# A change to a kernel

A Trainium2 kernel in raw Bass. Each change is traced through the code before it is run; then its result is given, and at the end why.

## The inputs

From the reference program:

~~~python
kernel_name = 'mk_flamingo_gated_d1_seqx_r4_356c52'
~~~

The reference program's inputs, by name, type and shape:

~~~text
x: float32 [32, 128, 512]
ctx_2048: float32 [32, 128, 512]
g_xattn: float32 [1]
g_ffn: float32 [1]
L0_xattn_q_w: float32 [512, 512]
L0_xattn_q_b: float32 [512]
L0_xattn_k_w: float32 [512, 512]
L0_xattn_k_b: float32 [512]
L0_xattn_v_w: float32 [512, 512]
L0_xattn_v_b: float32 [512]
L0_xattn_k_img_w: float32 [512, 512]
L0_xattn_k_img_b: float32 [512]
L0_xattn_v_img_w: float32 [512, 512]
L0_xattn_v_img_b: float32 [512]
L0_xattn_o_w: float32 [512, 512]
L0_xattn_o_b: float32 [512]
L0_xattn_norm_q_w: float32 [512]
L0_xattn_norm_k_w: float32 [512]
L0_xattn_norm_k_img_w: float32 [512]
L0_ffn_W_fc: float32 [2048, 512]
L0_ffn_W_proj: float32 [512, 2048]
~~~

## The kernel

This version passes the check below. Parts that the changes do not touch are left out, as marked.

~~~python
from contextlib import ExitStack
import concourse.bass as bass
from concourse import mybir
F32 = mybir.dt.float32
F16 = mybir.dt.float16
BF16 = mybir.dt.bfloat16
ALU = mybir.AluOpType
ACT = mybir.ActivationFunctionType
AX = mybir.AxisListType
P = 128
LN_EPS = 1e-5
QK_EPS = 1e-6
# ... lines 13 to 24 left out
def gated_cross_attention_kernel(nc, x, ctx_t, gains, wq_t, wk_t, wv_t, wo_t, q_b, k_b, o_b, norm_q, norm_k, v_b,
                                 w_fc_t, w_proj_t, out):
    NT = x.shape[0]
    D = x.shape[2]
    C = D // P
    HID = w_fc_t.shape[2]
    M = HID // P
    HD = 32
    H = D // HD
    J = 4
    NG = NT // J
    R = 2 * P
    UP = 4
    LAG = 4
    NU = HID * D // (P * 512)
    HALVES = 11
    TD = 3
    TABS = 4
    TAHEAD = 3
    PR = 3
    assert C == 4 and M == 4 * UP and H == 16 and NT % J == 0
    stack = ExitStack()
    with stack:
        def sb(name, shape, dt=F32):
            return stack.enter_context(nc.sbuf_tensor(name, shape, dt))
        def sem(name):
            return stack.enter_context(nc.semaphore(name))
        def sems(name, n):
            return [sem(f"{name}{i}") for i in range(n)]
        score_pair = stack.enter_context(nc.psum_tensor("score_pair", [P, 1024], F32))
        score_ps = [score_pair[:, 0:512], score_pair[:, 512:1024]]
        score_ps += [stack.enter_context(nc.psum_tensor(f"score_ps{i}", [P, 512], F32)) for i in (2, 3)]
        k_ps, q_ps, v_ps = score_ps[0:3]
        up_pair = stack.enter_context(nc.psum_tensor("up_pair", [P, 1024], F32))
        up_ps, up_b = up_pair[:, 0:512], up_pair[:, 512:1024]
        mix_pair = stack.enter_context(nc.psum_tensor("mix_pair", [P, 1024], F32))
        mix_ps, tr_a = mix_pair[:, 0:512], mix_pair[:, 512:1024]
        o_ps = tr_a
        fc_ps = mix_ps[:, 512 - 8 * NU:512]
        pv_ps = [bank[:, 0:8 * (HD + 1)].rearrange("p (b u d) -> p b u d", b=2, d=HD + 1) for bank in (mix_ps, tr_a)]
# ... lines 65 to 76 left out
        w_hi = [sb(f"w{n}_hi", [P, C, D], F16) for n in "qkvo"]
        w_lo = [sb(f"w{n}_lo", [P, C, D], F16) for n in "qkvo"]
# ... lines 79 to 83 left out
        w2 = sb("w2", [P, M, D], BF16)
        qb_sb = sb("qb_sb", [P, D])
        kb_sb = sb("kb_sb", [P, D])
        qk_norm = sb("qk_norm", [P, D])
        o_const = sb("o_const", [P, D])
# ... lines 89 to 103 left out
        x_sb = [sb(f"x_sb{i}", [P, D]) for i in range(4)]
        ctx_sb = [sb(f"ctx_sb{i}", [P, D]) for i in range(2)]
# ... lines 106 to 109 left out
        xn = sb("xn", [P, D])
        x_rows = sb("x_rows", [P, 2, D], F16)
        xt = sb("xt", [P, 2, D], F16)
# ... lines 113 to 121 left out
        ct_hi = sb("ct_hi", [P, D], F16)
        ct_lo = sb("ct_lo", [P, D], F16)
        q_raw = sb("q_raw", [P, D])
        k_raw = sb("k_raw", [P, D])
        square_out = sb("square_out", [P, D], BF16)
# ... lines 127 to 132 left out
        k_weighted = sb("k_weighted", [P, D])
        q_rows = sb("q_rows", [P, 2, D], F16)
        k_rows = sb("k_rows", [P, 2, D], F16)
        qt = sb("qt", [P, 2, D], F16)
        kt = sb("kt", [P, 2, D], F16)
# ... lines 138 to 147 left out
        at_rows = sb("at_rows", [P, 2, D], F16)
        at = sb("at", [P, 2, D], F16)
        at_hi, at_lo = at[:, 0, :], at[:, 1, :]
        x1 = [sb(f"x1_{j}", [P, D]) for j in range(LAG)]
# ... lines 152 to 155 left out
        x1n = sb("x1n", [P, D])
        x1_rows = sb("x1_rows", [P, 2, D], F16)
# ... lines 158 to 163 left out
        h_gain = sb("h_gain", [P, 2])
        out_sb = [sb(f"out_sb{i}", [P, D]) for i in range(2)]
        big = sb("big", [P, 4 * C * 512])
        stage = [big[:, s * 2048:(s + 1) * 2048] for s in range(4)]
        ht_hi, ht_lo = ([big[:, o + 4096 * i:o + 4096 * i + 2048].bitcast(F16) for i in range(2)] for o in (0, 2048))
        abs_w = [sb(f"abs_w{i}", [P, 1024], BF16) for i in range(TABS)]
        t_scale = [out_sb[0][:, :].bitcast(BF16), sb("t_scale1", [P, 1024], BF16), out_sb[1][:, :].bitcast(BF16)]
        pv_lo = t_scale[1][:, :].bitcast(F32).rearrange("p (i b u d) -> p i b u d", i=2, b=2, u=4)
        hh_parts = abs_w[0][:, 0:3 * R].rearrange("p (n r) -> p n r", n=3)
        vb_wide = x1[0][:, :].rearrange("p (c k) -> p c k", c=C)
        ob_in = x1[1]
        nk_in = x1[2]
# ... lines 176 to 196 left out
        out_free = sems("out_free", 2)
# ... lines 198 to 225 left out
        up_done, relu_ready, hhi_ready, h_ready, hlo_ready, hh_ready, hsum_ready = (
            sem(n) for n in ("up_done", "relu_ready", "hhi_ready", "h_ready", "hlo_ready", "hh_ready", "hsum_ready"))
        hms_ready, hrms_ready, hgain_ready = (sem(n) for n in ("hms_ready", "hrms_ready", "hgain_ready"))
        hss_done = sem("hss_done")
        ones_b_ready, hpart_ready = sem("ones_b_ready"), sems("hpart_ready", 4)
        down_done, out_ready = (sem(n) for n in ("down_done", "out_ready"))
# ... lines 232 to 235 left out
        def piece(t, f):
            return UP * t - 2 * UP + f
# ... lines 238 to 241 left out
        def ternary_place(p):
            if p < NU // 2:
                return w1[:, p // 2, p % 2 * 1024:(p % 2 + 1) * 1024]
            return w2[:, 2 * p - NU:2 * p - NU + 2, :].rearrange("p m d -> p (m d)")
# ... lines 246 to 248 left out
        def _(sp):
            def load_x(t, b):
                need(sp, x1_ready, t - 3)
                sp.dma_start(x_sb[b][:, :], x[bass.ds(t, 1), :, :]).then_inc(x_in[b], 16)
            def load_context(t, par):
                if t == 2:
                    sp.wait_ge(ctx_part_ready, 1)
                    sp.wait_ge(k_done, 1)
                    sp.wait_ge(v_done, 1)
                need(sp, clo_ready, t - 2)
                sp.dma_start(ctx_sb[par][:, :], ctx_t[bass.ds(t, 1), :, :]).then_inc(ctx_in[par], 16)
            def load_weight(s, w):
                sp.dma_start(stage[s], w).then_inc(stage_in[s], 16)
            def load_small(dst, src, done):
                sp.dma_start(dst[:, :], src).then_inc(done, 16)
            def load_ternary(b):
                if b < 4:
                    sp.wait_ge(w_lo_ready[b], 1)
                    sp.wait_ge((q_done, k_done, v_done, wov_done)[b], 1)
                else:
                    sp.wait_ge(abs_ready, 2 * (b - 2) + 2)
                    sp.wait_ge(sign_ready, 2 * (b - 2) + 2)
                s = ternary_stage(b)[0]
                src = w_fc_t[:, b, :] if b < 4 else w_proj_t[:, (b - 4) * 4:(b - 3) * 4, :]
                sp.dma_start(stage[s], src).then_inc(stage_in[s], 16)
            def chunks(tile):
                return tile[:, :, :].rearrange("p s (c n) -> p (s c) n", c=C)
            def flat(rows):
                return rows[:, :, :].rearrange("p s d -> p (s d)")
            def transpose_x(t):
                sp.wait_ge(xlo_ready, t)
                sp.wait_ge(q_done, t)
                sp.dma_start_transpose(chunks(xt), flat(x_rows)).then_inc(xt_in, 16)
            def transpose_q(t):
                sp.wait_ge(qlo_ready, t + 1)
                need(sp, s_done, t)
                sp.dma_start_transpose(chunks(qt), flat(q_rows)).then_inc(qt_in, 16)
            def transpose_k(t):
                sp.wait_ge(klo_ready, t + 1)
                need(sp, s_done, t)
                sp.dma_start_transpose(chunks(kt), flat(k_rows)).then_inc(kt_in, 16)
            def transpose_x1(t):
                sp.wait_ge(flo_ready, t + 1)
                need(sp, up_done, 2 * UP * (t // 2 - 1))
                sp.dma_start_transpose(ft[t // 2 % 2][:, :, t % 2 * P:(t % 2 + 1) * P], flat(x1_rows)).then_inc(ft_in, 16)
            def transpose_p(t, b):
                n = 4 * t + b
                sp.wait_ge(plo_ready, n + 1)
                if b == 0:
                    need(sp, alo_ready, t)
                else:
                    need(sp, pv_done, n - 3)
                sp.dma_start_transpose(chunks(pt[b]), flat(p_rows[n % PR])).then_inc(pt_in[b], 16)
            def transpose_at(t):
                sp.wait_ge(alo_ready, t + 1)
                need(sp, o_done, t)
                sp.dma_start_transpose(chunks(at), flat(at_rows)).then_inc(at_in, 16)
# ... lines 306 to 311 stand in the diff
                    transpose_p(t, b)
                transpose_x1(t - 1)
                store(NT - LAG - 2, (NT - 2) % LAG)
                transpose_at(t)
                store(NT - LAG - 1, (NT - 1) % LAG)
                transpose_x1(t)
            def slot(t):
                s = t - 1
                if t < NT:
                    transpose_p(t, 0)
                    transpose_p(t, 1)
                    transpose_p(t, 2)
                if t + 3 < NT:
                    load_context(t + 3, (t + 3) % 2)
                if t < NT:
                    transpose_p(t, 3)
                if t + 1 < NT:
                    transpose_k(t + 1)
                    transpose_q(t + 1)
                if t < NT:
                    transpose_at(t)
                if t + 3 < NT:
                    load_x(t + 3, (t + 3) % 4)
                if t + 2 < NT:
                    transpose_x(t + 2)
                if s >= 0 and t >= 3:
                    transpose_x1(s)
                if s >= LAG:
                    store(s - LAG, s % LAG)
            load_x(0, 0)
            load_context(0, 0)
            load_weight(0, wq_t)
            load_x(1, 1)
# ... lines 345 to 401 left out
            load_x(6, 2)
            transpose_p(3, 2)
            transpose_p(3, 3)
            load_ternary(7)
            transpose_k(4)
            transpose_q(4)
            transpose_at(3)
            transpose_p(4, 0)
            transpose_x(5)
            transpose_x1(2)
            transpose_p(4, 1)
            load_context(7, 1)
            transpose_p(4, 2)
            transpose_p(4, 3)
            load_context(6, 0)
            transpose_q(5)
            transpose_at(4)
            transpose_k(5)
            load_x(7, 3)
            transpose_x1(3)
            transpose_x(6)
            transpose_p(5, 0)
            transpose_p(5, 1)
            transpose_p(5, 2)
            transpose_p(5, 3)
            transpose_k(6)
            transpose_q(6)
            transpose_at(5)
            load_x(8, 0)
            transpose_x1(4)
            store(0, 0)
            load_context(8, 0)
            transpose_x(7)
# ... lines 435 to 444 stand in the diff
                pe.wait_ge(consts_ready, 5)
                pe.wait_ge(xn_ready, 1)
                for c in range(C):
                    last = nc.tensor.transpose(tr_a[:, c * P:(c + 1) * P], xn[:, c * P:(c + 1) * P], ident[:, :])
                last.then_inc(xt_done, 1)
            def project(dst, hi, lo, w, done):
                for c in range(C):
                    col = slice(c * P, (c + 1) * P)
                    nc.tensor.matmul(dst[:, :], hi[:, col], w_hi[w][:, c, :], start=(c == 0), stop=False)
                    nc.tensor.matmul(dst[:, :], hi[:, col], w_lo[w][:, c, :], start=False, stop=False)
                    last = nc.tensor.matmul(dst[:, :], lo[:, col], w_hi[w][:, c, :], start=False, stop=(c == C - 1))
                last.then_inc(done, 1)
            def project_first(dst, rows, w, done):
                pe.wait_ge(stage_in[w], 16)
                for c in range(C):
                    last = nc.tensor.matmul(dst[:, :], rows[:, c * P:(c + 1) * P], stage[w][:, c * D:(c + 1) * D],
                                            start=(c == 0), stop=(c == C - 1))
                last.then_inc(done, 1)
            def first_query():
                pe.wait_ge(xt_first_ready, 1)
                project_first(q_ps, xt_first, 0, q_done)
            def first_key():
                pe.wait_ge(ctx_in[0], 16)
                project_first(k_ps, ctx_sb[0], 1, k_done)
            def first_value():
                pe.wait_ge(ctx_in[0], 16)
                project_first(v_ps, ctx_sb[0], 2, v_done)
            def spread(dst, column, done, eye=ident):
                nc.tensor.matmul(dst[:, 0:P], column.to_broadcast([P, P]), eye[:, :], start=True, stop=True).then_inc(done, 1)
            def ffn_up(g, j, f, dst, banks=2):
                t, i, n = J * g + j, (j // 2 + 1) % 2, UP * (j % 2) + f
                if n == 0:
                    pe.wait_ge(ft_in, 16 * t)
                need(pe, relu_ready, piece(t, f) - banks + 1)
                if piece(t, f) == 0:
                    pe.wait_ge(tern_ready, NU // 2)
                    pe.wait_ge(raw_ready, HALVES)
                if t == J and f == 0:
                    pe.wait_ge(tscale_ready, 2 * NU)
                if f == 1 and j % 2 == 0 and g < NG:
                    need(pe, hms_ready, pairs_before(g, j))
                for u in range(2):
                    m = 2 * n + u
                    half = slice(u * R, (u + 1) * R)
                    for c in range(C):
                        w = w1[:, c, m * P:(m + 1) * P]
# ... lines 491 to 497 stand in the diff
                for m in blocks:
                    if t % 2 == 0 and m % 2 == 0:
                        pe.wait_ge(hlo_ready, UP * (t - t % 2) + m // 2 + 1)
# ... lines 501 to 508 stand in the diff
                pe.wait_ge(hsum_ready, 2 * UP * (t // 2 + 1))
                pe.wait_ge(relu_ready, UP * (t + 2))
                for i in range(2):
                    nc.tensor.matmul(up_ps[:, i:i + 1], hh_sum[:, i * P:(i + 1) * P], ones_col[:, :], start=True,
                                     stop=True).then_inc(hss_done, 1)
            def square_sums_split(t):
                if t == 2:
                    pe.wait_ge(ones_b_ready, 1)
                pe.wait_ge(hpart_ready[3], t // 2)
                pe.wait_ge(relu_ready, UP * (t + 2))
                for i in range(2):
                    for n in range(3):
                        last = nc.tensor.matmul(up_ps[:, i:i + 1], hh_parts[:, n, i * P:(i + 1) * P], ones_b[:, 0:1],
                                                start=(n == 0), stop=(n == 2))
                    last.then_inc(hss_done, 1)
            def group_sum(n, dst):
                nc.tensor.matmul(dst, group_mean[:, :], abs_w[n // 2 % TABS][:, n % 2 * 512:(n % 2 + 1) * 512], start=True,
                                 stop=True).then_inc(gsum_done, 1)
            def ternary_pair(p, t=0):
                if p == 0:
                    pe.wait_ge(ctx_top_ready, 2)
                pe.wait_ge(abs_ready, p + 1)
                need(pe, raw_ready, p)
                group_sum(2 * p, up_ps)
                group_sum(2 * p + 1, up_b)
                if p < NU // 2:
                    need(pe, attn_ready, 2 * t - 1)
                    for k in range(8):
                        last = nc.tensor.matmul(fc_ps[:, 16 * p + 2 * k:16 * p + 2 * k + 2], abs_w[p % TABS][:, k * P:(k + 1) * P],
                                                group_mean[:, 0:P:GROUP], start=True, stop=True)
                    last.then_inc(fc_cols, 1)
            def ternary_half(n):
# ... lines 541 to 543 left out
            def scores(t):
# ... lines 545 to 551 left out
                for u in range(4):
                    col = slice(u * P, (u + 1) * P)
                    for n, (q, k) in enumerate(((qt_hi, kt_hi), (qt_hi, kt_lo), (qt_lo, kt_hi))):
                        for b in range(4):
                            row = slice(b * HD, (b + 1) * HD)
                            last = nc.tensor.matmul(score_ps[b][:, col], q[row, col], k[row, col], start=(n == 0),
                                                    stop=(n == 2))
                last.then_inc(s_done, 1)
            def values(t):
                need(pe, x1_ready, t)
                need(pe, out_ready, t - LAG)
                if t == 0:
                    pe.wait_ge(attn_set, 2)
                    pe.wait_ge(setup_dve, 1)
                if t == 2:
                    pe.wait_ge(fc_top_ready, 1)
                for b in range(4):
                    pe.wait_ge(pt_in[b], 16 * t + 16)
                    for u in range(4):
                        h = 4 * u + b
                        q = slice(u * P, (u + 1) * P)
                        dst = pv_ps[b // 2][:, b % 2, u, :]
                        nc.tensor.matmul(dst, pt[b][:, 0, q], v_hi[:, h, :], start=True, stop=False)
                        nc.tensor.matmul(dst, pt[b][:, 0, q], v_lo[:, h, :], start=False, stop=False)
                        last = nc.tensor.matmul(dst, pt[b][:, 1, q], v_hi[:, h, :], start=False, stop=True)
                    last.then_inc(pv_done, 1)
            def wide_values(t):
                need(pe, x1_ready, t)
                need(pe, out_ready, t - LAG)
                for b in range(4):
# ... lines 582 to 586 left out
                    for u in range(4):
                        h = 4 * u + b
                        q = slice(u * P, (u + 1) * P)
                        dst = wide_ps[b // 2][:, b % 2, u, :]
                        nc.tensor.matmul(dst, pt[b][:, 0, q], v_both[:, h, :], start=True, stop=False)
                        last = nc.tensor.matmul(dst[:, 0:HD + 1], pt[b][:, 1, q], v_hi[:, h, :], start=False, stop=True)
                    last.then_inc(pv_done, 1)
            def project_out(t):
                if t == 0:
                    pe.wait_ge(w_lo_ready[3], 1)
                pe.wait_ge(ctx_top_ready, min(NT, t + 3))
                pe.wait_ge(at_in, 16 * t + 16)
                project(o_ps, at_hi, at_lo, 3, o_done)
            def spread_context(t, dst):
# ... lines 601 to 605 left out
                spread(dst, ctx_part[:, :], ctx_spread, ident_b)
            def spread_fc_top():
                pe.wait_ge(fc_top_part, 1)
                spread(mix_ps, fc_top[:, :], fc_top_spread)
            def spread_weight(s, dst):
# ... lines 611 to 615 left out
                spread(dst, w_top[:, s:s + 1], w_top_spread)
            def constant_row():
# ... lines 618 to 620 left out
                for c in range(C):
                    last = nc.tensor.matmul(tr_a[:, :], vb_wide[:, c, :], stage[3][:, c * D:(c + 1) * D], start=(c == 0),
                                            stop=(c == C - 1))
                last.then_inc(wov_done, 1)
            def next_keys(t):
# ... lines 626 to 629 left out
                project(k_ps, ct_hi, ct_lo, 1, k_done)
# ... lines 631 to 641 left out
            def next_context(t):
                pe.wait_ge(attn_ready, 2 * t + 2)
                pe.wait_ge(ctx_part_ready, t + 3)
                spread(tr_a, ctx_part[:, :], ctx_spread, ident_b)
            def warm(n, t=0):
                pe.wait_ge(w_hi_ready, 1)
                need(pe, attn_ready, 2 * t - 1)
                for _ in range(n):
                    nc.tensor.matmul(mix_ps[:, 0:384], group_mean[:, :], warm_rows, start=True, stop=True)
            def slot(t):
                s = t - 1
                g, j = s // J, s % J
                more = not last_slot(t)
                scores(t)
                ffn_down(s - LAG, range(4, 12), mix_ps)
                project_out(s)
                ffn_up(g, j, 0, up_b)
                ffn_down(s - LAG, range(12, 15), mix_ps)
                if more:
                    next_keys(t)
                ffn_down(s - LAG, range(15, 16), mix_ps)
                if s % 2 == 0:
                    square_sums_split(s - LAG)
                if more:
                    next_queries(t)
                    ffn_up(g, j, 1, up_ps)
                    next_values(t)
                wide_values(t)
                ffn_up(g, j, 2, up_b)
                if more:
                    ffn_up(g, j, 3, up_ps)
                if t + 2 < NT:
                    next_context(t)
                ffn_down(s + 1 - LAG, range(0, 4 if more else 16), mix_ps)
            def closing_slot():
                t, s, g = NT - 1, NT - 2, NG - 1
                scores(t)
                ffn_down(s - LAG, range(4, 12), mix_ps)
                project_out(s)
                ffn_down(s - LAG, range(12, 15), mix_ps)
                ffn_up(g, 2, 0, up_b)
                square_sums(s - LAG)
                ffn_down(s - LAG, range(15, 16), mix_ps)
# ... lines 685 to 702 stand in the diff
            first_rows()
            spread_weight(0, up_b)
            spread_weight(1, up_b)
            first_query()
            first_key()
            spread_weight(2, up_b)
            spread_weight(3, up_ps)
            spread_context(1, up_ps[:, P:2 * P])
            first_value()
            scores(0)
            constant_row()
            ternary_pair(0)
            next_keys(0)
            next_queries(0)
            next_values(0)
            values(0)
            warm(5, 1)
            next_context(0)
            ternary_pair(1, 1)
            ternary_pair(2, 1)
            warm(5, 1)
            ternary_pair(3, 1)
            warm(4, 1)
            scores(1)
            ternary_pair(4, 1)
            project_out(0)
            next_keys(1)
            next_queries(1)
            values(1)
            ternary_pair(5, 2)
            next_context(1)
            next_values(1)
            ternary_pair(6, 2)
            ternary_pair(7, 2)
            scores(2)
            project_out(1)
# ... lines 739 to 743 left out
            values(2)
# ... lines 745 to 751 left out
            project_out(2)
# ... lines 753 to 761 left out
            values(3)
# ... lines 763 to 772 left out
            project_out(3)
            ternary_half(27)
            next_keys(4)
            ternary_half(28)
            ffn_up(0, 3, 1, up_ps, 1)
            next_queries(4)
            next_values(4)
            values(4)
            ternary_half(29)
            ffn_up(0, 3, 2, up_ps, 1)
            ffn_down(0, range(0, 4), mix_ps)
            next_context(4)
            ternary_half(30)
            ffn_up(0, 3, 3, up_ps, 1)
            ternary_half(31)
            ffn_down(0, range(4, 12), mix_ps)
            scores(5)
            project_out(4)
            ffn_up(1, 0, 0, up_b)
            square_sums(0)
            ffn_up(1, 0, 1, up_ps)
            next_keys(5)
            next_queries(5)
            ffn_down(0, range(12, 15), mix_ps)
            ffn_down(0, range(15, 16), mix_ps)
            ffn_up(1, 0, 2, up_b)
            next_values(5)
            values(5)
            ffn_up(1, 0, 3, up_ps)
            next_context(5)
            ffn_down(1, range(0, 4), mix_ps)
            for t in range(6, NT - 1):
                slot(t)
            closing_slot()
            last_piece(0)
            ffn_down(NT - LAG, range(8, 12), k_ps)
# ... lines 809 to 825 stand in the diff
                nc.scalar.activation(dst, src, ACT.Copy, scale=scale).then_inc(done, 1)
            def x_first():
                act.wait_ge(xt_done, 1)
                copy_hi(xt_first, tr_a[:, :], xt_first_ready)
            def x_hi(t):
                act.wait_ge(xn_ready, t + 1)
                need(act, xt_in, 16 * (t - 1))
                copy_hi(x_rows[:, 0, :], xn[:, :], xhi_ready)
            def q_hi(t):
                act.wait_ge(qrms_ready, t + 1)
                need(act, qt_in, 16 * t)
                nc.scalar.activation(q_rows[:, 0, :], q_raw[:, :], ACT.Identity, scale=q_rms[:, :]).then_inc(qhi_ready, 1)
            def k_hi(t):
                act.wait_ge(kw_ready, t + 1)
                act.wait_ge(krms_ready, t + 1)
                need(act, kt_in, 16 * t)
                nc.scalar.activation(k_rows[:, 0, :], k_weighted[:, :], ACT.Identity,
                                     scale=k_rms[:, :]).then_inc(khi_ready, 1)
            def context_hi(t, par):
                act.wait_ge(ctx_scale_ready, t + 1)
                need(act, v_done, t)
                nc.scalar.activation(ct_hi[:, :], ctx_sb[par][:, :], ACT.Identity,
                                     scale=ctx_scale[:, :]).then_inc(chi_ready, 1)
            def square_sum(t, raw, raw_ready, total, done, other, others):
                act.wait_ge(raw_ready, t + 1)
                need(act, done, t)
                need(act, other, others)
                nc.scalar.activation(square_out[:, :], raw[:, :], ACT.Square,
                                     accum_out=total[:, :]).then_inc(done, 1)
            def v_hi_of(t):
                act.wait_ge(v_done, t + 1)
                need(act, pv_done, 4 * t)
# ... lines 858 to 863 left out
            def relu(g, j, f, src):
# ... lines 865 to 870 left out
                nc.scalar.activation(h_sb[k % 3][:, :], src[:, :], ACT.Relu, scale=relu_scale[:, :]).then_inc(relu_ready, 1)
            def halves(g, j, f):
                k, n = piece(J * g + j, f), UP * (j % 2) + f
                act.wait_ge(relu_ready, k + 1)
                nc.scalar.activation(ht_hi[(j // 2 + 1) % 2][:, n * 512:(n + 1) * 512], h_sb[k % 3][:, :],
# ... lines 876 to 881 left out
            def squares(g, j, f):
                k, n = piece(J * g + j, f), UP * (j % 2) + f
                act.wait_ge(h_ready, k + 1)
                if n == 0:
                    need(act, hss_done, 2 * pairs_before(g, j))
                    dst = hh_sum
                else:
                    need(act, hsum_ready, 2 * UP * pairs_before(g, j) + max(0, n - 2))
                    dst = hh_sb[f % 2]
                nc.scalar.activation(dst[:, :], h_sb[k % 3][:, :], ACT.Square).then_inc(hh_ready, 1)
# ... lines 892 to 915 left out
            def exps(t, b):
# ... lines 917 to 919 left out
                for u in range(4):
                    rows = score_ps[b][:, u * P:(u + 1) * P]
                    last = nc.scalar.activation(rows, rows, ACT.Exp, scale=exp_scale[:, :],
                                                bias=exp_bias[:, 4 * b + u:4 * b + u + 1])
                last.then_inc(exp_ready, 1)
            def probs_hi(t, b):
# ... lines 926 to 929 left out
                copy_hi(p_rows[n % PR][:, 0, :], score_ps[b][:, :], phi_ready)
# ... lines 931 to 999 left out
            def closing_slot():
                t, s, g = NT - 1, NT - 2, NG - 1
# ... lines 1002 to 1234 left out
            for j in range(2):
                for f in range(UP):
                    relu(NG, j, f, score_ps[1 + (UP * j + f) % 3])
                    halves(NG, j, f)
                    squares(NG, j, f)
        @block.vector
        def _(dve):
            def sub_lo(dst, src, hi, hi_ready, n, done):
                dve.wait_ge(hi_ready, n)
                nc.vector.tensor_tensor(dst, src, hi, ALU.subtract).then_inc(done, 1)
            def row_stats(src, raw, mv, pair, done, n):
# ... lines 1246 to 1252 left out
                nc.vector.tensor_scalar(pair[:, 1:2], mv[:, 1:2], LN_EPS, X_SCALE ** -2, ALU.add,
# ... lines 1254 to 1263 left out
            def context_top(t, spread=tr_a):
# ... lines 1265 to 1301 left out
            def context_lo(t, par):
                dve.wait_ge(chi_ready, t)
                dve.wait_ge(ctx_scale_ready, t + 1)
                need(dve, v_done, t)
                nc.vector.scalar_tensor_tensor(out=ct_lo[:, :], in0=ctx_sb[par][:, :], scalar=ctx_scale[:, :],
                                               in1=ct_hi[:, :], op0=ALU.mult, op1=ALU.subtract).then_inc(clo_ready, 1)
            def q_out(t):
                dve.wait_ge(q_done, t + 1)
                if t == 0:
                    dve.wait_ge(qb_in_ready, 16)
                need(dve, qlo_ready, t)
                nc.vector.scalar_tensor_tensor(out=q_raw[:, :], in0=q_ps[:, :],
                                               scalar=q_unscale[:, :] if t else 1.0 / X_SCALE, in1=qb_sb[:, :],
                                               op0=ALU.mult, op1=ALU.add).then_inc(qraw_ready, 1)
            def k_out(t):
                dve.wait_ge(k_done, t + 1)
                if t == 0:
                    dve.wait_ge(kb_in_ready, 16)
                need(dve, klo_ready, t)
                nc.vector.scalar_tensor_tensor(out=k_raw[:, :], in0=k_ps[:, :],
                                               scalar=k_unscale[:, :] if t else 1.0, in1=kb_sb[:, :],
                                               op0=ALU.mult, op1=ALU.add).then_inc(kraw_ready, 1)
            def v_lo_of(t):
                dve.wait_ge(vhi_ready, t + 1)
                if t == 0:
                    dve.wait_ge(v_scale_ready, 1)
                need(dve, pv_done, 4 * t)
                nc.vector.scalar_tensor_tensor(out=v_lo[:, :, 0:HD], in0=v_ps[:, :].rearrange("p (h d) -> p h d", d=HD),
                                               scalar=V_SCALE if t else v_scale_first[:, :], in1=v_hi[:, :, 0:HD], op0=ALU.mult,
                                               op1=ALU.subtract).then_inc(vlo_ready, 1)
            def ffn_out(g, j, src):
                dve.wait_ge(down_done, J * g + j - LAG + 1)
                dve.wait_ge(hgain_ready, pairs_before(g, j))
# ... lines 1335 to 1340 stand in the diff
                nc.vector.tensor_scalar(h_ms[:, :], up_ps[:, 0:2], ms_scale[:, :], FFN_EPS, ALU.mult,
                                        ALU.add).then_inc(hms_ready, 1)
            def hidden_split(t):
                if t == 2:
                    dve.wait_ge(tern_ready, NU)
                dve.wait_ge(hsum_ready, 2 * UP * (t // 2 + 1))
                need(dve, hss_done, t if t > 2 else 0)
                nc.vector.tensor_copy(hh_parts[:, 0, :], hh_sum[:, 0:R]).then_inc(hpart_ready[0], 1)
                dve.wait_ge(hpart_ready[0], t // 2)
                nc.vector.tensor_tensor(hh_sum[:, 0:R], hh_sum[:, 0:R], hh_parts[:, 0, :],
                                        ALU.subtract).then_inc(hpart_ready[1], 1)
                dve.wait_ge(hpart_ready[1], t // 2)
                nc.vector.tensor_copy(hh_parts[:, 1, :], hh_sum[:, 0:R]).then_inc(hpart_ready[2], 1)
                dve.wait_ge(hpart_ready[2], t // 2)
                nc.vector.tensor_tensor(hh_parts[:, 2, :], hh_sum[:, 0:R], hh_parts[:, 1, :],
                                        ALU.subtract).then_inc(hpart_ready[3], 1)
            def ternary_mask(p):
                dve.wait_ge(tscale_ready, 2 * p + 2)
                if p < NU // 2:
                    dve.wait_ge(fc_cols, p + 1)
                nc.vector.tensor_tensor(abs_w[p % TABS][:, :], abs_w[p % TABS][:, :], t_scale[p % TD][:, :],
                                        ALU.is_gt).then_inc(tmask_ready, 1)
            def ternary_clip(p):
                dve.wait_ge(raw_ready, p + 1)
                nc.vector.tensor_scalar(t_scale[p % TD][:, :], t_scale[p % TD][:, :], TERNARY_CLIP, None,
                                        ALU.max).then_inc(tscale_ready, 2)
            def ternary_half(n):
                p = n // 2
                dve.wait_ge(gsum_done, n + 1)
                need(dve, tsigned_ready, p - TD + 1)
                need(dve, tmask_ready, p - TD + 1)
                nc.vector.tensor_scalar(t_scale[p % TD][:, n % 2 * 512:(n % 2 + 1) * 512], up_b, TERNARY_CLIP, None,
                                        ALU.max).then_inc(tscale_ready, 1)
# ... lines 1374 to 1384 left out
            def score_top(t, b):
                n, heads = 4 * t + b, slice(4 * b, 4 * b + 4)
# ... lines 1387 to 1390 left out
                nc.vector.tensor_reduce(m_top[:, heads], score_ps[b][:, :].rearrange("p (u k) -> p u k", k=P), AX.X,
# ... lines 1392 to 1394 left out
                nc.vector.tensor_scalar(exp_bias[:, heads], m_top[:, heads], minus_scale[:, :], LOG_P_SCALE, ALU.mult,
                                        ALU.add).then_inc(bias_ready, 1)
            def probs_lo(t, b):
# ... lines 1398 to 1401 left out
                sub_lo(rows[:, 1, :], score_ps[b][:, :], rows[:, 0, :], phi_ready, n + 1, plo_ready)
            def x1_out(t, j):
                dve.wait_ge(o_done, t + 1)
                dve.wait_ge(xb_ready, t + 1)
                need(dve, out_ready, t - LAG + 1)
                nc.vector.scalar_tensor_tensor(out=x1[j][:, :], in0=o_ps[:, :], scalar=o_unscale[t % 3][:, :], in1=x_sb[j][:, :],
                                               op0=ALU.mult, op1=ALU.add).then_inc(x1_ready, 1)
            def x1_stats(t, j):
                dve.wait_ge(x1_ready, t + 1)
                need(dve, x1n_ready, t)
                row_stats(x1[j][:, :], ln2_raw, ln2_mv, ln2_in, ln2_ready, t)
# ... lines 1413 to 1421 left out
            def wide_attention(t, i):
# ... lines 1423 to 1427 left out
                nc.vector.tensor_tensor(rows, wide_ps[i][:, :, :, 0:HD],
                                        pv_lo[:, i],
                                        ALU.add).then_inc(attn_sum, 1)
# ... lines 1431 to 1464 left out
            def constant_row():
# ... lines 1466 to 1468 left out
                chain(nc.vector.tensor_tensor(o_const[:, :], tr_a[:, :], ob_in[:, :], ALU.add))
# ... lines 1470 to 1475 left out
            def ffn_scales():
                dve.wait_ge(fc_top_spread, 1)
                nc.vector.tensor_reduce(fc_top_all[:, :], mix_ps[:, 0:P], AX.X, ALU.max).then_inc(fc_top_ready, 1)
                dve.wait_ge(fc_top_ready, 1)
                chain(nc.vector.tensor_scalar(tmp_c[:, 1:2], fc_top_all[:, :], TERNARY_CLIP, D * X_SCALE / R_MAX, ALU.max, ALU.mult))
                chain(nc.vector.reciprocal(relu_scale[:, :], tmp_c[:, 1:2]))
                chain(nc.vector.tensor_scalar(tmp_c[:, 1:2], fc_top_all[:, :], TERNARY_CLIP, D / R_MAX, ALU.max, ALU.mult))
# ... lines 1483 to 1495 left out
            def slot(t):
# ... lines 1497 to 1506 left out
                if s % 2 == 0:
                    hidden_split(s - LAG)
# ... lines 1509 to 1518 left out
                ffn_out(g, j, mix_ps)
# ... lines 1520 to 1535 left out
            def closing_slot():
                t, s, g = NT - 1, NT - 2, NG - 1
# ... lines 1538 to 1542 left out
                ffn_out(g, 2, mix_ps)
# ... lines 1544 to 1550 left out
                ffn_out(g, 3, k_ps)
# ... lines 1552 to 1587 left out
            def constants():
# ... lines 1589 to 1593 left out
                nc.vector.memset(tmp_c[:, 0:1], 0.0).then_inc(out_free[0], 16)
                nc.vector.memset(tmp_c[:, 1:2], 0.0).then_inc(out_free[1], 16)
# ... lines 1596 to 1799 left out
            context_lo(6, 0)
            ternary_half(31)
            score_tops(5)
            hidden_mean_square(1, 0)
            probs_lo(5, 0)
            ternary_signed(14)
            ternary_signed(15)
            probs_lo(5, 1)
            next_context(7)
            next_rows(7)
            ternary_mask(14)
            ternary_mask(15)
            ternary_final(14)
            ternary_final(15)
            k_out(6)
            probs_lo(5, 2)
            probs_lo(5, 3)
            q_out(6)
            ffn_out(1, 0, mix_ps)
            x1_out(4, 0)
            k_lo(6)
            x1_stats(4, 0)
            q_lo(6)
            attention(5, 0)
            attention(5, 1)
            v_lo_of(6)
            normed_lo(4)
            attention_lo(5)
            context_top(7)
            context_scale(7, 1)
            x_lo(7)
            for t in range(6, NT - 1):
                slot(t)
# ... lines 1833 to 1842 stand in the diff
                count = t + 1
                if t == 0:
                    pool.wait_ge(consts_ready, 5)
                pool.wait_ge(pair_ready, 4 * t + 4)
                need(pool, done, t)
                nc.gpsimd.tensor_tensor(rstd[:, :], pair[:, 1:2], minus_half[:, 0:1], ALU.pow).then_inc(rstd_ready, 1)
                pool.wait_ge(consts_ready, 5)
                pool.wait_ge(rstd_ready, count)
                nc.gpsimd.tensor_scalar(dst, src, pair[:, 0:1], rstd[:, :], ALU.add, ALU.mult).then_inc(done, 1)
            def rms(t, ss, ss_ready, ms, ms_ready, scale, out_rms, done, used):
                count, before = t + 1, t
                pool.wait_ge(consts_ready, 5)
                pool.wait_ge(ss_ready, count)
                need(pool, used, before)
                nc.gpsimd.tensor_scalar(ms[:, :], ss[:, :], scale ** -2 / D, QK_EPS * scale ** -2, ALU.mult,
                                        ALU.add).then_inc(ms_ready, 1)
                pool.wait_ge(ms_ready, count)
                nc.gpsimd.tensor_tensor(out_rms[:, :], ms[:, :], minus_half[:, 0:1], ALU.pow).then_inc(done, 1)
            def x_norm(t, b):
                if t == 1:
                    pool.wait_ge(xt_done, 1)
                elif t > 1:
                    pool.wait_ge(xlo_ready, t - 1)
                norm_rows(t, x_sb[b][:, :], ln1_in, ln1_ready, ln1_rstd, ln1_rstd_ready, xn[:, :], xn_ready)
            def q_norm(t):
                rms(t, q_ss, qss_ready, q_ms, qms_ready, QK_SCALE, q_rms, qrms_ready, qlo_ready)
            def k_weight(t):
                if t == 0:
                    pool.wait_ge(qkn_ready, 1)
                pool.wait_ge(kraw_ready, t + 1)
                need(pool, klo_ready, t)
                nc.gpsimd.tensor_tensor(k_weighted[:, :], k_raw[:, :], qk_norm[:, :], ALU.mult).then_inc(kw_ready, 1)
            def k_rms_of(t):
                rms(t, k_ss, kss_ready, k_ms, kms_ready, 1.0, k_rms, krms_ready, klo_ready)
            def hidden_lo(g, j, f):
                k = piece(J * g + j, f)
                n = UP * (j % 2) + f
                i = (j // 2 + 1) % 2
                rows = slice(n * 512, (n + 1) * 512)
# ... lines 1882 to 1884 left out
                nc.gpsimd.tensor_tensor(ht_lo[i][:, rows], h_sb[k % 3][:, :], ht_hi[i][:, rows],
                                        ALU.subtract).then_inc(hlo_ready, 1)
            def hidden_sum(g, j, f):
                n = UP * (j % 2) + f
# ... lines 1889 to 1891 left out
                need(pool, hsum_ready, 2 * UP * pairs_before(g, j) + n - 1)
                nc.gpsimd.tensor_tensor(hh_sum[:, :], hh_sum[:, :], hh_sb[f % 2][:, :], ALU.add).then_inc(hsum_ready, 1)
                if n == 2 * UP - 1:
                    pool.wait_ge(hsum_ready, 2 * UP * pairs_before(g, j) + n)
                    nc.gpsimd.tensor_tensor(hh_sum[:, 0:R], hh_sum[:, 0:R], hh_sum[:, R:2 * R], ALU.add).then_inc(hsum_ready, 1)
            def hidden_gain(g, j):
# ... lines 1898 to 1903 left out
                nc.gpsimd.tensor_scalar(h_gain[:, :], h_rms[:, :], out_gain[:, :], 1.0, ALU.mult,
                                        ALU.mult).then_inc(hgain_ready, 1)
            def x1_norm(t, j):
                need(pool, flo_ready, t)
                norm_rows(t, x1[j][:, :], ln2_in, ln2_ready, ln2_rstd, ln2_rstd_ready, x1n[:, :], x1n_ready)
            def rows_plus_constant(t, j):
                if t == 0:
                    pool.wait_ge(setup_dve, 1)
                nc.gpsimd.tensor_tensor(x_sb[j][:, :], x_sb[j][:, :], o_const[:, :], ALU.add).then_inc(xb_ready, 1)
            def closing_slot():
                t, s, g = NT - 1, NT - 2, NG - 1
# ... lines 1915 to 2044 left out
            hidden_gain(NG, 0)
            for j in range(2):
                for f in range(UP):
                    hidden_lo(NG, j, f)
                    hidden_sum(NG, j, f)
            hidden_gain(NG, 2)
# ... lines 2051 to 2082 left out
~~~

## The check

Each version is built for the chip and then run in the instruction-level simulator with its race detector on. The run must end, and the outputs must be finite and agree with the reference within bounds. A version can fail by a data race, a semaphore race, a deadlock, NaN or inf, wrong values, a read of memory that it has not written, or a refusal by the build. The simulator fills memory that was never written with NaN and refuses most reads of bytes that still belong to an earlier tile.

## Change 1, to the kernel above

~~~diff
--- before.py
+++ after.py
@@ -306,6 +306,10 @@
             def store(t, i):
                 sp.wait_ge(out_ready, t + 1)
                 sp.dma_start(out[bass.ds(t, 1), :, :], out_sb[i % 2][:, :]).then_inc(out_free[i % 2], 16)
+            def store_half(i):
+                cols = slice(i * (D // 2), (i + 1) * (D // 2))
+                sp.wait_ge(out_ready, NT + i)
+                sp.dma_start(out[NT - 1, :, cols], out_sb[1][:, cols]).then_inc(out_free[1], 16)
             def last_transposes():
                 t = NT - 1
                 for b in range(4):
@@ -435,10 +439,12 @@
             for t in range(6, NT - 1):
                 slot(t)
             last_transposes()
-            for i in range(LAG):
+            for i in range(LAG - 1):
                 store(NT - LAG + i, i)
             for i in range(2):
-                sp.wait_ge(out_free[i], 16 * (NT // 2 + 1))
+                store_half(i)
+            for i in range(2):
+                sp.wait_ge(out_free[i], 16 * (NT // 2 + 1 + i))
         @block.tensor
         def _(pe):
             def first_rows():
@@ -491,7 +497,7 @@
                         nc.tensor.matmul(dst[:, half], w, ft[i][:, c, :], start=(c == 0), stop=False)
                         last = nc.tensor.matmul(dst[:, half], w, ft[i][:, C + c, :], start=False, stop=(c == C - 1))
                 last.then_inc(up_done, 1)
-            def ffn_down(t, blocks, dst):
+            def ffn_down(t, blocks, dst, cols=slice(0, 512)):
                 i = t // 2 % 2
                 if 0 in blocks and dst is mix_ps:
                     pe.wait_ge(attn_ready, min(2 * NT, 2 * (t + LAG) + 2))
@@ -501,8 +507,8 @@
                     if t == 0:
                         pe.wait_ge(tern_ready, (NU + m) // 2 + 1)
                     row = slice(m * R + t % 2 * P, m * R + t % 2 * P + P)
-                    nc.tensor.matmul(dst[:, :], ht_hi[i][:, row], w2[:, m, :], start=(m == 0), stop=False)
-                    last = nc.tensor.matmul(dst[:, :], ht_lo[i][:, row], w2[:, m, :], start=False, stop=(m == M - 1))
+                    nc.tensor.matmul(dst[:, cols], ht_hi[i][:, row], w2[:, m, cols], start=(m == 0), stop=False)
+                    last = nc.tensor.matmul(dst[:, cols], ht_lo[i][:, row], w2[:, m, cols], start=False, stop=(m == M - 1))
                     if m == M - 1:
                         last.then_inc(down_done, 1)
             def square_sums(t):
@@ -685,18 +691,19 @@
                 pe.wait_ge(plo_ready, 4 * t + 1)
                 ffn_down(t - LAG, range(0, 12), k_ps)
                 ffn_up(g, 2, 1, up_ps)
+                values(t)
                 ffn_down(t - LAG, range(12, 16), k_ps)
                 ffn_up(g, 2, 2, up_b)
-                values(t)
                 ffn_up(g, 2, 3, up_ps)
                 ffn_up(g, 3, 0, up_b)
+                project_out(t)
                 ffn_up(g, 3, 1, up_ps)
-                project_out(t)
                 pe.wait_ge(out_ready, NT - LAG)
                 ffn_down(NT - LAG, range(0, 4), k_ps)
                 ffn_up(g, 3, 2, up_b)
                 ffn_down(NT - LAG, range(4, 8), k_ps)
                 ffn_up(g, 3, 3, up_ps)
+                ffn_down(NT - 3, range(0, 4), mix_ps)
             def last_piece(n):
                 ffn_up(NG, n // UP, n % UP, score_ps[1 + n % 3], 3)
             spread_context(0, up_b)
@@ -809,17 +816,19 @@
             last_piece(1)
             ffn_down(NT - LAG, range(12, 16), k_ps)
             square_sums(NT - LAG)
+            for n in range(2, 5):
+                last_piece(n)
+                ffn_down(NT - 3, range(4 * n - 4, 4 * n), mix_ps)
             pe.wait_ge(x1_ready, NT)
-            for n in range(2, 6):
+            for n in range(5, 8):
                 last_piece(n)
-                ffn_down(NT - 3, range(4 * n - 8, 4 * n - 4), tr_a)
-            last_piece(6)
-            last_piece(7)
-            pe.wait_ge(out_ready, NT - LAG)
-            ffn_down(NT - 2, range(0, 16), mix_ps)
+                ffn_down(NT - 2, range(4 * n - 20, 4 * n - 16), tr_a)
+            ffn_down(NT - 2, range(12, 16), tr_a)
             square_sums(NT - 2)
-            pe.wait_ge(out_ready, NT - 2)
-            ffn_down(NT - 1, range(0, 16), tr_a)
+            pe.wait_ge(out_ready, NT - LAG + 1)
+            ffn_down(NT - 1, range(0, 16), k_ps, slice(0, D // 2))
+            pe.wait_ge(relu_ready, UP * NT - 1)
+            ffn_down(NT - 1, range(0, 16), score_ps[1], slice(D // 2, D))
         @block.scalar
         def _(act):
             def copy_hi(dst, src, done, scale=1.0):
@@ -1335,6 +1344,13 @@
                 dve.wait_ge(out_free[j % 2], 16 * (2 * g - 1 + j // 2))
                 nc.vector.scalar_tensor_tensor(out=out_sb[j % 2][:, :], in0=src[:, :], scalar=h_gain[:, j % 2:j % 2 + 1],
                                                in1=x1[j][:, :], op0=ALU.mult, op1=ALU.add).then_inc(out_ready, 1)
+            def last_out(i):
+                cols = slice(i * (D // 2), (i + 1) * (D // 2))
+                dve.wait_ge(down_done, NT + i)
+                dve.wait_ge(hgain_ready, NT // 2)
+                dve.wait_ge(out_free[1], 16 * (NT // 2))
+                nc.vector.scalar_tensor_tensor(out=out_sb[1][:, cols], in0=score_ps[i][:, cols], scalar=h_gain[:, 1:2],
+                                               in1=x1[3][:, cols], op0=ALU.mult, op1=ALU.add).then_inc(out_ready, 1)
             def hidden_mean_square(g, j):
                 n = pairs_before(g, j)
                 dve.wait_ge(hss_done, 2 * n)
@@ -1833,10 +1849,11 @@
             closing_slot()
             hidden_mean_square(NG, 0)
             ffn_out(NG, 0, k_ps)
-            ffn_out(NG, 1, tr_a)
+            ffn_out(NG, 1, mix_ps)
             hidden_mean_square(NG, 2)
-            ffn_out(NG, 2, mix_ps)
-            ffn_out(NG, 3, tr_a)
+            ffn_out(NG, 2, tr_a)
+            last_out(0)
+            last_out(1)
         @block.gpsimd
         def _(pool):
             def norm_rows(t, src, pair, pair_ready, rstd, rstd_ready, dst, done):
~~~

### Trace

1. The diff, in order.
   - SP gains `store_half(i)`: half of `out_sb[1]` to `out[NT-1]`, waiting `out_ready` NT+i and adding 16 to `out_free[1]`.
   - The SP tail now has three full stores, two half stores and new final `out_free` thresholds.
   - `ffn_down` gains `cols`, applied to `dst` and `w2`.
   - PE `closing_slot`: `values(t)` moves before blocks 12..15 of NT-5, `project_out(t)` moves before `ffn_up(g,3,1)`, and blocks 0..3 of NT-3 are added on `mix_ps`.
   - PE tail: NT-3 goes to `mix_ps`, NT-2 to `tr_a`, and NT-1 is split between `k_ps` and `score_ps[1]`.
   - DVE gains `last_out(i)`, and its tail sources are changed to match.

2. Output counts. `ffn_out` for tile u raises `out_ready` to u+1, so after `ffn_out(NG,2,tr_a)` it is NT-1. `last_out(0)` makes it NT and `last_out(1)` makes it NT+1. The stores wait NT-3, NT-2, NT-1, and the halves wait NT and NT+1. Each half therefore leaves after its own write. The second DVE write touches columns 256..511 while the first DMA reads 0..255, so the bytes are disjoint.

3. `out_free`. The memset gives 16 to each. Buffer 0 gets NT/2 stores, total 16(NT/2+1), which is the final wait for i=0. Buffer 1 gets NT/2-1 full stores and two halves, total 16(NT/2+2), which is the wait for i=1. Can the two half DMAs sharing the semaphore mislead a wait? The final wait asks for the full sum, and the Trainium skill's DMA page says only a full count means all data landed; here that sum includes both. `last_out` waits 16·NT/2, reached by 1+(NT/2-1) increments before either half exists. In `last_out(1)` the same threshold has already been met on DVE, so increments from the first half decide nothing.

4. `down_done`. Completions run in PE order: NT-5, NT-4, NT-3, NT-2, then NT-1 twice. The first half of NT-1 gives NT and the second NT+1, exactly what `last_out(i)` waits for. Each call covers `range(0, 16)`, so each reaches `m == M - 1` and increments once.

5. `mix_ps`, blocks 0..3 of NT-3 in `closing_slot`. Could the last attention still be reading it? `0 in blocks and dst is mix_ps` holds, and the wait is min(2NT, 2(NT+1)+2)=2NT on `attn_ready`, both halves of tile NT-1. Before that, `values(NT-1)` overwrote the NT-6 result only after `out_ready` NT-5, which is `ffn_out(g,2,mix_ps)`. No `values` follows.

6. Are the hidden rows for NT-3 ready? NT is a multiple of 4, so NT-3 is odd and has no `hlo_ready` wait. NT-4 has the same pair index, and its blocks 0..7 were issued earlier with waits for m up to 6. That covers 0..3. In the tail, blocks 4..7, 8..11 and 12..15 come at n=2,3,4, after NT-4's blocks 12..15. All sixteen appear once, with `start` at 0 and `stop` at 15.

7. `tr_a`. `project_out(NT-1)` fills it and `x1_out` reads it. `pe.wait_ge(x1_ready, NT)` stands before n=5, ahead of NT-2's first block. The ranges are n=5: 0..3, n=6: 4..7, n=7: 8..11, then 12..15. The `hlo_ready` waits are 4(NT-2)+m/2+1: blocks 0..3 need pieces 0 and 1, 4..7 need 2 and 3, 8..11 need 4 and 5, and 12..15 need 6 and 7. All are issued beforehand, so no cycle arises there. `hidden_gain(NG,0)`, first in the pool's final sequence, depends on `square_sums(NT-LAG)`, issued before piece 2.

8. `k_ps` for NT-1. The earlier content is NT-4, read by `ffn_out(NG,0,k_ps)`, which makes `out_ready` NT-3. The new wait is NT-LAG+1=NT-3, so that read is over. The DVE then reads `mix_ps` and `tr_a` while PE fills `k_ps`: different banks.

9. `score_ps[1]` for NT-1. Pieces 0, 3 and 6 used it, since 1+n%3=1. Piece 6 has index 4NT-8+6=4NT-2, and its relu brings `relu_ready` to 4NT-1, exactly `UP * NT - 1`. Piece 7 is in `score_ps[2]`. The final `square_sums` had already waited for UP·NT, so the new line is even redundant. `last_out(0)` may read bank 0 while PE writes bank 1; the halves of `score_pair` are separate 2 KiB banks.

10. Does `start` on 256 columns harm anything? The PSUM page of the Trainium skill says `first_mm` clears bits over the whole bank. Each half lives alone in its bank, so nothing partial is lost. `w2[:, m, cols]` gives 256 moving columns, and `score_ps[i][:, cols]` is read at the same columns that were written. `last_out` has one PSUM input, `x1[3]` matches (NT-1)%4=3, and gain column 1 is that of odd tiles.

11. `h_gain` for the last pair. `last_out` waits `hgain_ready` NT/2, the number of pairs including the last. `hidden_mean_square(NG, 2)` comes earlier on DVE, and PE's `square_sums(NT - 2)` precedes the out-ready wait NT-3. That wait is fed by tile NT-4, whose gain does not need NT-2, so no loop.

12. Moved `values(NT-1)`. It waits `x1_ready` NT-1, `out_ready` NT-5 and the four `pt_in`. SP issues the P transposes first in `last_transposes`; b=3 needs `pv_done` 4(NT-1), all values of tile NT-2, already issued. The group open in `k_ps` is untouched because `pv_ps` lies in the mix banks. `out_ready` NT-5 needs square sums of NT-6, also issued earlier. Would ACT place `relu(g,2,2)` before `probs_hi(t,3)`, or DVE place `ffn_out(g,3,k_ps)` before `probs_lo(t,3)`? Either would form a cycle, but those bodies are left out.

13. Moved `project_out(NT-1)`. It waits `at_in`, behind `transpose_x1(NT-2)` and `store(NT-6)` on SP. The former needs `up_done` 8((NT-2)/2-1)=4NT-16, the count before piece (g,2,0), so it is met. `store(NT-LAG-1)` stands after `transpose_at`. ACT's place for the attention copy against `relu(g,3,1)` is not printed either. `ffn_up(g,3,1)` still follows `ffn_up(g,3,0)`, so piece order is kept.

14. Weighing. Counts, banks and columns all close. The riskiest new access is the write of NT-1's second half into `score_ps[1]`, closed by `pe.wait_ge(relu_ready, UP * NT - 1)`. The residual risk is a cycle from the two moved PE calls against unprinted ACT, DVE or pool order; nothing printed shows one. The forecast is a pass, with deadlock next.

Verdict before the run: it passes the check (chance of passing: 80 in 100).

### Result

The version passed the check.

## Why change 1 passed

A near version deadlocked:

~~~text
DeadlockException: Deadlock detected!
simulate(): machine quiescent with 40 timeline(s) still parked — deadlock:
  core 0 I-1126: parked on SemWait { wait: SyncWait { sync_type: semaphore, id: 237, ant_name: Some("out_ready"), wait_mode: sem_ge_imm, wait_value: Some(33), wait_reg: None }, receive_overhead_ns: 0 }
  core 0 I-17773: parked on SemWait { wait: SyncWait { sync_type: semaphore, id: 236, ant_name: Some("down_done"), wait_mode: sem_ge_imm, wait_value: Some(33), wait_reg: None }, receive_overhead_ns: 11 }
[cut]
~~~

From that version to this one:

~~~diff
--- before.py
+++ after.py
@@ -828,5 +828,5 @@
             pe.wait_ge(out_ready, NT - LAG + 1)
             ffn_down(NT - 1, range(0, 16), k_ps, slice(0, D // 2))
-            pe.wait_ge(relu_ready, UP * (NT - 2) + 4 * UP)
+            pe.wait_ge(relu_ready, UP * NT - 1)
             ffn_down(NT - 1, range(0, 16), score_ps[1], slice(D // 2, D))
         @block.scalar
~~~

The tightest place is the second half of tile NT-1, written into `score_ps[1]`. That bank held last pieces 0, 3 and 6. Piece 6 has index 4NT-2, so its relu has read the bank once `relu_ready` is 4NT-1, exactly what `pe.wait_ge(relu_ready, UP * NT - 1)` asks.

The count must also be reachable. `piece` numbers the last relu, j=1 and f=3 of group NG, 4NT-1, so the semaphore ends at 4NT. The near version asked for `UP * (NT - 2) + 4 * UP` = 4NT+8, which no relu ever supplies. PE therefore stops before the second half. Its last matmul never raises `down_done` to NT+1, so `last_out(1)` stays parked, and so does the store waiting for `out_ready` NT+1. The message shows both waits at 33, hence NT=32: wanted 136, ceiling 128, now 127. The PE wait itself is not among the printed message lines, but the single differing line pins it.

The new line orders nothing extra. `square_sums(NT - 2)`, earlier on PE, already waits `UP * (t + 2)` = 4NT, so its relus are done. What the line must do is stay at or below 4NT. The rule, a `wait_ge` above the total of all increments never ends, comes from the code's counts and the message.

The trace in hindsight. The forecast was right. Step 9 decided it: it recounted piece 6 as 4NT-2, the wait as 4NT-1, and noted that `square_sums` had already waited for 4NT, which also shows the threshold is reachable. Steps 2 and 4 correctly count the `out_ready` and `down_done` chain that the near version left parked, and step 3 correctly counts `out_free`. Steps 12 and 13 left the ACT, DVE and pool order open because those bodies are not printed; the completed run settles that the moved `values` and `project_out` calls form no cycle in the simulator. A run on a chip is not run.

To carry over. When a tail is split and gains a semaphore wait, recount the total increments that semaphore ever receives and check the threshold from both sides: high enough to cover the last reader of the reused bank, and no higher than that total.
